# Four message-passing graph layers over 3125 nodes and 53125 edges

A Trainium2 kernel in raw Bass, and a series of changes to it. Each change is traced through the code, then its result is given.

After set-up, the kernel runs as a sequence of blocks that form node passes and edge passes. A typical node pass walks `NW` = 25 windows of up to 128 nodes with `over_windows`: the scalar engine normalises rows, the tensor engine transposes and multiplies them, and the results are written to a DRAM table. An edge pass walks `NT` = 440 tiles in groups of `U` = 8 with `over_tiles`: gpsimd gathers table rows into `ring`, the vector engine builds one-hot matrices `oh` from the local destinations `dl`, the tensor engine multiplies them into PSUM, and the vector engine adds each product to its window's accumulator. The attention layer has an extra pass over `nI` groups that finds each node's largest score with a scan over transposed scores. Order between and within engines comes from semaphores with cumulative counts, and `wait_at_least` leaves out a wait whose value is a Python integer not above zero.

## The inputs

The reference program's inputs, by name, type and shape:

~~~text
x: float32 [3125, 256]
src: int32 [53125]
dst: int32 [53125]
edge_attr_10: float32 [53125, 10]
edge_attr_4: float32 [53125, 4]
edge_weight: float32 [53125]
L0_gnn_w_00_0: float32 [64, 64]
L0_gnn_w_11_0: float32 [64, 64]
L0_gnn_w_01_1: float32 [64, 64]
L0_gnn_w_10_1: float32 [64, 64]
L0_gnn_fc_w1: float32 [10, 64]
L0_gnn_fc_w2: float32 [64, 1]
L1_gnn_W1: float32 [512, 512]
L1_gnn_b1: float32 [512]
L1_gnn_W2: float32 [512, 256]
L1_gnn_b2: float32 [256]
L2_gnn_W: float32 [256, 256]
L2_gnn_att_src: float32 [8, 32]
L2_gnn_att_dst: float32 [8, 32]
L2_gnn_bias: float32 [256]
L2_gnn_ln_gamma: float32 [256]
L2_gnn_ln_beta: float32 [256]
L3_gnn_epsilon: float32 [1, 1]
L3_gnn_w1: float32 [512, 256]
L3_gnn_b1: float32 [512]
L3_gnn_g1: float32 [512]
L3_gnn_beta1: float32 [512]
L3_gnn_w2: float32 [256, 512]
L3_gnn_b2: float32 [256]
L3_gnn_g2: float32 [256]
L3_gnn_beta2: float32 [256]
~~~

## The kernel

This version passes the check below. Parts that the changes do not touch are left out, as marked.

~~~python
from contextlib import ExitStack
import numpy as np
import concourse.bass as bass
import concourse.mybir as mybir
F32 = mybir.dt.float32
I32 = mybir.dt.int32
ALU = mybir.AluOpType
ACT = mybir.ActivationFunctionType
AX = mybir.AxisListType
DVE_ONLY = (mybir.EngineType.DVE,)
PE_ONLY = (mybir.EngineType.PE,)
SP_ONLY = (mybir.EngineType.SP,)
P = 128
N, D = 3125, 256
E = 53125
NW = -(-N // P)
LAST = N - (NW - 1) * P
U = 8
NT = 440
assert NT % U == 0 and NT * P >= E + NW * (P - 1)
ER = 125
EC = E // ER
MUL = 64
HID = 512
HEADS, CH = 8, 32
RB, RS = 10, 12
EG = -(-EC // RS)
EB = 4
assert ER * EC == E and EG % EB == 0
REC = 7
SRC, DST, EWT, COEF = 0, 1, 2, 3
A0 = 5 * P
ACCW = A0 + 4
FAR = 1.0e6
BIG = 1.0e30
EPS = 1e-5
SLOPE = 0.2
C_RAD = float(np.float32(1.679177) / 8.0 / np.sqrt(2.0 * MUL) / 4.0)
def wait_at_least(eng, sem, value):
    if not isinstance(value, int) or value > 0:
        eng.wait_ge(sem, value)
def wait_alone(eng, sem, value, waited):
    if not isinstance(value, int) or value > 0:
        eng.wait_ge(sem, value)
        eng.sem_inc(waited, 1)
def over_tiles(eng, step):
    for u in range(U):
        step(u, u, 0)
    with eng.Fori(1, NT // U) as it:
        for u in range(U):
            step(it * U + u, u, it)
def over_windows(eng, step):
    step(0, 0, 0)
    step(1, 1, 0)
    with eng.Fori(1, NW // 2) as i:
        step(i * 2, 0, i)
        step(i * 2 + 1, 1, i)
    step(NW - 1, 0, NW // 2)
class Chain:
    def __init__(self, eng, sem, at=0):
        self.eng, self.sem, self.at = eng, sem, at
    def link(self, ins):
        ins.then_inc(self.sem, 1)
        self.at = self.at + 1
        self.eng.wait_ge(self.sem, self.at)
def one(ap):
    return ap.rearrange("p a f -> p (a f)")
def gnn_kernel(nc, x, src, dst, attr10, attr4, ew, w00, w11, w01, w10, fc1, fc2, W1, b1, W2, b2,
               gW, att_s, att_d, gbias, ggam, gbet, eps3, w1, b31, g1, be1, w2, b32, g2, be2, out):
    with ExitStack() as ctx:
        def sb(name, shape, dt=F32):
            return ctx.enter_context(nc.sbuf_tensor(name, shape, dt))
        def sem(name):
            return ctx.enter_context(nc.semaphore(name))
        rec_d = nc.dram_tensor("rec_d", (E + P, REC), F32, kind="Internal").ap()
        tab0 = nc.dram_tensor("tab0", (N, D), F32, kind="Internal").ap()
        tab1 = nc.dram_tensor("tab1", (N, HID), F32, kind="Internal").ap()
        tab2 = nc.dram_tensor("tab2", (N, D + HEADS), F32, kind="Internal").ap()
        tab2a = nc.dram_tensor("tab2a", (N, HEADS), F32, kind="Internal").ap()
        tab3 = nc.dram_tensor("tab3", (N, D), F32, kind="Internal").ap()
# ... lines 81 to 89 left out
        plan = sb("plan", [P, NT + 2 * U], I32)
        first = plan[0:1, 0:NT]
        win = plan[32:33, :]
        idx = sb("idx", [P, U], I32)
        dl = sb("dl", [P, U])
        co = sb("co", [P, U, 4])
        oh = sb("oh", [P, U, P])
        ohk = sb("ohk", [P, 2, 4, P])
        stage = sb("stage", [P, 2, ACCW])
        turned = sb("turned", [P, 2, A0])
        ident = sb("ident", [P, P])
        iota_n = sb("iota_n", [P, P])
        iota_i = sb("iota_i", [P, P], I32)
# ... lines 103 to 112 left out
        ps = ctx.enter_context(nc.psum_tensor("ps", [P, 8, 512], F32))
        def by_window(table):
            return table[0:(NW - 1) * P, :].rearrange("(w p) f -> p w f", p=P)
        def store_rows(eng, table, w, rows_ap, s):
            if isinstance(w, int) and w == NW - 1:
                eng.dma_start(table[w * P:N, :], rows_ap[0:LAST, :]).then_inc(s, 16)
            else:
                eng.dma_start(table[bass.ds(w * P, P), :], rows_ap).then_inc(s, 16)
        a10 = big[0:ER, 0:EG * RS * RB]
        o = EG * RS * RB
# ... lines 123 to 136 left out
        S = accf[:, o:o + NW + 1]; o += NW + 1
# ... lines 138 to 164 left out
            def _(sp):
                sp.wait_ge(s_set, 4)
                sp.dma_start(a10[:, 0:EC * RB], attr10.rearrange("(p j) c -> p (j c)", p=ER)).then_inc(s_in, 16)
                sp.dma_start(a4, attr4.rearrange("(p j) c -> p (j c)", p=ER)).then_inc(s_in, 16)
                sp.dma_start(ewn, ew.rearrange("(p j) -> p j", p=ER)).then_inc(s_in, 16)
                sp.dma_start(srci, src.rearrange("(p j) -> p j", p=ER)).then_inc(s_in, 16)
                sp.dma_start(dsti, dst.rearrange("(p j) -> p j", p=ER)).then_inc(s_in, 16)
                sp.dma_start(xs[:, 0:NW - 1, :], by_window(x)).then_inc(s_in, 16)
                sp.dma_start(xs[0:LAST, NW - 1, :], x[(NW - 1) * P:N, :]).then_inc(s_in, 16)
                sp.wait_ge(s_in, 7 * 16)
# ... lines 175 to 211 left out
            def _(pool):
                pool.iota(iota_i[:, :], [[1, P]], base=0, channel_multiplier=0).then_inc(s_p, 1)
                pool.iota(tile_i, [[1, NT]], base=0, channel_multiplier=0).then_inc(s_p, 1)
                pool.memset(ident[:, :], 0.0).then_inc(s_p, 1)
                pool.wait_ge(s_p, 3)
                pool.affine_select(out=ident[:, :], in_=ident[:, :], compare_op=ALU.not_equal, fill=1.0,
                                   base=0, pattern=[[-1, P]], channel_multiplier=1).then_inc(s_p, 1)
        nB = EG // EB
        with nc.Block() as block:
            @block.vector
            def _(dve):
# ... lines 223 to 248 left out
                dve.wait_ge(s_planp, 2)
                ch.link(dve.tensor_tensor(tile_f, ps[:, 7, 0:NT], i128, ALU.add))
                dve.tensor_scalar(first[0:1, :], tile_f[0:1, :], float(E), None, ALU.min).then_inc(s_plan, 1)
                dve.wait_ge(s_planp, 3)
                ch.link(dve.tensor_scalar(w128[:, :], ps[:, 7, 0:NT], float(P * (NW - 1)), None, ALU.min))
                dve.tensor_scalar(win[0:1, U:U + NT], w128[32:33, :], 1.0 / P, None, ALU.mult).then_inc(s_plan, 1)
                with dve.Fori(0, nB) as it:
                    dve.wait_ge(s_radk, it)
                    dve.tensor_copy(blk, a10[:, bass.ds(it * (EB * RS * RB), EB * RS * RB)]).then_inc(s_blk, 1)
                    dve.wait_ge(s_blkT, it + 1)
                    dve.tensor_copy(blkT.rearrange("p (b e) -> p b e", e=P)[:, :, 0:ER],
                                    ps[0:RS * RB, 0, :].rearrange("p (b e) -> p b e", e=P)[:, :, 0:ER]).then_inc(s_cpT, 1)
                    dve.wait_ge(s_rad, it + 1)
                    dve.tensor_scalar(rad[:, bass.ds(it * (EB * RS), EB * RS)], ps[0:ER, 7, 0:EB * RS],
                                      C_RAD, None, ALU.mult).then_inc(s_radk, 1)
                dve.wait_ge(s_radk, nB)
                dve.tensor_tensor(recn[:, :, COEF:COEF + 4], a4.rearrange("p (j c) -> p j c", c=4),
                                  rad[:, 0:EC].rearrange("p (j o) -> p j o", o=1).to_broadcast([ER, EC, 4]),
                                  ALU.mult).then_inc(s_recr, 1)
            @block.tensor
            def _(pe):
                pe.wait_ge(s_plan, 1)
                nc.tensor.matmul(ps[:, 7, 64:64 + NW + 1], ones[0:ER, :], cnt, start=True, stop=True).then_inc(s_planp, 1)
                pe.wait_ge(s_plan, 2)
                nc.tensor.matmul(ps[:, 7, 0:NT], dlb[0:NW, :], Mt[0:NW, :], start=True, stop=True).then_inc(s_planp, 1)
                pe.wait_ge(s_plan, 3)
                nc.tensor.matmul(ps[:, 7, 0:NT], c128[0:NW, :], Mt[0:NW, :], start=True, stop=True).then_inc(s_planp, 1)
                pe.wait_ge(s_plan, 4)
                with pe.Fori(0, nB) as it:
                    pe.wait_ge(s_blk, it + 1)
                    for b in range(EB):
                        t = nc.tensor.transpose(ps[0:RS * RB, 0, P * b:P * b + ER], blk[:, RS * RB * b:RS * RB * (b + 1)],
                                                ident[0:ER, 0:ER])
                    t.then_inc(s_blkT, 1)
                    pe.wait_ge(s_cpT, it + 1)
                    for b in range(EB):
                        for j in range(6):
# ... lines 286 to 288 left out
                            if k % 4 == 3:
                                t.then_inc(s_h, 1)
                    for b in range(EB):
                        for j in range(6):
                            k = 6 * b + j
                            if k % 4 == 0:
                                pe.wait_ge(s_silu, it * 6 + k // 4 + 1)
                            t = nc.tensor.matmul(ps[0:ER, 7, 2 * k:2 * k + 2], hid[:, P * k:P * k + ER], fw2,
                                                 start=True, stop=True)
                    t.then_inc(s_rad, 1)
            @block.scalar
            def _(act):
                with act.Fori(0, nB) as it:
                    for q in range(6):
                        act.wait_ge(s_h, it * 6 + q + 1)
                        v = ps[:, 1 + q, :].rearrange("p (b e) -> p b e", e=P)[:, :, 0:ER]
                        act.activation(hid[:, 512 * q:512 * (q + 1)].rearrange("p (b e) -> p b e", e=P)[:, :, 0:ER],
                                       v, ACT.Silu, scale=float(1.0 / np.sqrt(10.0))).then_inc(s_silu, 1)
            @block.sync
            def _(sp):
                sp.wait_ge(s_recr, 1)
                sp.dma_start(rec_d[0:E, :].rearrange("(p j) c -> p (j c)", p=ER),
                             recn.rearrange("p j c -> p (j c)")).then_inc(s_recw, 16)
                sp.dma_start(rec_d[E:E + P, :], padr).then_inc(s_recw, 16)
                sp.wait_ge(s_recw, 32)
# ... lines 314 to 342 left out
        with nc.Block() as block:
            @block.vector
            def _(dve):
                norm_stats(dve, nm, xs)
                def put(t, half, m, k, scale):
                    o_ = wB[MUL * half:MUL * (half + 1), t, :]
                    o_ = o_[:, 0:MUL] if m is None else o_[:, MUL:].rearrange("p (o m) -> p o m", m=3)[:, :, m]
# ... lines 350 to 361 left out
            def _(act):
                norm_root(act, nm)
                def step(w, u, i):
                    i = one(xs[:, bass.ds(w, 1), :])
                    o_ = one(hn[:, bass.ds(w, 1), :])
                    sc, bi = rstd[:, bass.ds(w, 1)], nbias[:, bass.ds(w, 1)]
                    act.activation(o_[:, 0:MUL], i[:, 0:MUL], ACT.Relu, bias=bi, scale=sc)
                    act.activation(o_[:, MUL:].rearrange("p (m o) -> p o m", m=3),
                                   i[:, MUL:].rearrange("p (o m) -> p o m", m=3),
                                   ACT.Relu, bias=bi, scale=sc).then_inc(s_h0, 1)
                over_windows(act, step)
            @block.gpsimd
            def _(pool):
                pool.memset(accf[:, 0:NW * ACCW], 0.0).then_inc(s_z0, 1)
                pool.wait_ge(s_z0, 1)
            @block.sync
            def _(sp):
                sp.wait_ge(s_h0, NW)
                sp.dma_start(by_window(tab0), hn[:, 0:NW - 1, :]).then_inc(s_t0, 16)
                sp.dma_start(tab0[(NW - 1) * P:N, :], hn[0:LAST, NW - 1, :]).then_inc(s_t0, 16)
                sp.wait_ge(s_t0, 32)
        s_g = [sem(f"gathered_{u}") for u in range(U)]
        s_idx = sem("sources")
        s_dl = sem("local_destinations")
        def gather_rows(pool, table, width, s_free, pas, s_rec=None):
            g0 = 16 * (NT // U) * pas
            def step(n, u, it):
                if u == 0 and s_rec is not None:
                    pool.wait_ge(s_rec, (it + 1) * (16 * U))
                if u % 4 == 0:
                    for k in range(4):
                        wait_at_least(pool, s_g[u + k], g0 + it * 16)
                    pool.tensor_copy(idx[:, u:u + 4], rec[:, bass.ds(n, 4), SRC]).then_inc(s_idx, 1)
                    wait_alone(pool, s_idx, pas * 2 * (NT // U) + it * 2 + u // 4 + 1, waited)
                wait_alone(pool, s_free, n + 1 - U, waited)
                pool.indirect_dma_start(ring[:, u, 0:width], None, table,
                                        bass.IndirectOffsetOnAxis(idx[:, u:u + 1], 0)).then_inc(s_g[u], 16)
            over_tiles(pool, step)
            for u in range(U):
                pool.wait_ge(s_g[u], g0 + 16 * (NT // U))
        def window_values(eng_only, n, lag):
            _, v = nc.values_load_multi_w_load_instructions(
                win[0:1, bass.ds(n + (U - lag), U)], engines=eng_only, min_val=0, max_val=NW - 1,
                skip_runtime_bounds_check_because="the plan clamps the window")
            return v
        def local_dst(dve, n, it, pas, s_oh, made):
            wait_at_least(dve, s_oh, made)
            dve.tensor_tensor(dl[:, :], rec[:, bass.ds(n, U), DST], w128[:, bass.ds(n, U)], ALU.subtract).then_inc(s_dl, 1)
            dve.wait_ge(s_dl, pas * (NT // U) + 1 + it)
        def sems(L, *names):
            return [sem(f"{L}_{k}") for k in names]
        s_rec, s_co, s_oh, s_ohk, s_mm, s_acc = sems(
            "e0", "records", "coef", "onehot", "scaled", "products", "added")
        pas = 0
        g0 = 16 * (NT // U) * pas
        with nc.Block() as block:
            @block.sync
            def _(sp):
                with sp.Fori(0, NT // U) as it:
                    _, v = nc.values_load_multi_w_load_instructions(
                        first[0:1, bass.ds(it * U, U)], engines=SP_ONLY, min_val=0, max_val=E,
                        skip_runtime_bounds_check_because="the plan clamps the first edge")
                    for u in range(U):
                        sp.dma_start(rec[:, bass.ds(it * U + u, 1), :].rearrange("p a f -> p (a f)"),
                                     rec_d[bass.ds(v[u], P), :]).then_inc(s_rec, 16)
                    wait_alone(sp, s_rec, (it + 1) * (16 * U), waited)
            @block.gpsimd
            def _(pool):
                gather_rows(pool, tab0, D, s_acc, pas, s_rec)
            @block.scalar
            def _(act):
                def step(n, u, it):
                    if u == 0:
                        act.wait_ge(s_rec, (it + 1) * (16 * U))
                        wait_at_least(act, s_ohk, n)
                        act.activation(co[:, :, :], rec[:, bass.ds(n, U), COEF:COEF + 4], ACT.Copy).then_inc(s_co, 1)
                        act.wait_ge(s_co, it + 1)
                    act.wait_ge(s_oh, n + 1)
                    wait_at_least(act, s_mm, n - 1)
                    for k in range(4):
                        last = act.activation(ohk[:, u % 2, k, :], oh[:, u, :], ACT.Copy, scale=co[:, u, k:k + 1])
                    last.then_inc(s_ohk, 1)
                over_tiles(act, step)
            @block.vector
            def _(dve):
                state = {}
                def add(m, u):
                    dve.wait_ge(s_mm, m + 1)
                    wait_at_least(dve, s_acc, m)
                    a = one(acc0[:, bass.ds(state["w"][(u + 1) % U], 1), 0:A0 + 1])
                    p = ps[:, 2 * (u % 2):2 * (u % 2) + 2, :].rearrange("p b f -> p (b f)")[:, 0:A0 + 1]
                    dve.tensor_tensor(a, a, p, ALU.add).then_inc(s_acc, 1)
                def step(n, u, it):
                    if u == 0:
                        dve.wait_ge(s_rec, (it + 1) * (16 * U))
                        local_dst(dve, n, it, pas, s_oh, n)
                        state["w"] = window_values(DVE_ONLY, n, 1)
                    wait_at_least(dve, s_mm, n + 1 - U)
                    dve.tensor_scalar(oh[:, u, :], iota_n[:, :], dl[:, u:u + 1], None, ALU.is_equal).then_inc(s_oh, 1)
                    if not isinstance(n, int) or n >= 1:
                        add(n - 1, (u - 1) % U)
                over_tiles(dve, step)
                state["w"] = window_values(DVE_ONLY, NT, 1)
                add(NT - 1, U - 1)
            @block.tensor
            def _(pe):
                def step(n, u, it):
                    pe.wait_ge(s_ohk, n + 1)
                    pe.wait_ge(s_g[u], g0 + 16 + it * 16)
                    wait_at_least(pe, s_acc, n - 1)
                    k, b = ohk[:, u % 2], 2 * (u % 2)
                    h = ring[:, u, 0:D]
                    h4 = h.rearrange("p (m o) -> p m o", m=4)
                    mm = nc.tensor.matmul
                    mm(ps[:, b, 0:D], k[:, 0, :], h, start=True, stop=True)
                    for m in range(1, 4):
                        o_ = ps[:, b, D + P * (m - 1):D + P * m] if m < 3 else ps[:, b + 1, 0:P]
                        mm(o_, k[:, m, :], h4[:, 0:m + 1:m, :], start=True, stop=True)
                    mm(ps[:, b + 1, P:P + 1], oh[:, u, :], ones[:, 0:1], start=True, stop=True).then_inc(s_mm, 1)
                over_tiles(pe, step)
        deg = sb("deg", [P, NW])
        s_cp, s_tp, s_tk, s_mm, s_x, s_deg = sems("p0", "sums_kept", "turned", "turned_kept", "products", "added", "degree")
        with nc.Block() as block:
            @block.scalar
            def _(act):
                def step(w, u, i):
                    wait_at_least(act, s_tp, w - 1)
                    act.activation(stage[:, u, 0:A0], one(acc0[:, bass.ds(w, 1), 0:A0]), ACT.Copy).then_inc(s_cp, 1)
                over_windows(act, step)
            @block.tensor
# ... lines 492 to 507 left out
            def _(dve):
                dve.tensor_copy(deg[:, :], acc0[:, :, A0]).then_inc(s_deg, 1)
                def step(w, u, i):
                    dve.wait_ge(s_tp, w + 1)
                    wait_at_least(dve, s_mm, w - 1)
                    dve.tensor_copy(turned[:, u, :], ps[:, 2 * u:2 * u + 2, :].rearrange("p b f -> p (b f)")[:, 0:A0]).then_inc(s_tk, 1)
                    dve.wait_ge(s_mm, w + 1)
                    xw = one(xs[:, bass.ds(w, 1), :])
                    dve.tensor_tensor(xw, xw, ps[:, 4 + u, 0:D], ALU.add).then_inc(s_x, 1)
# ... lines 517 to 523 left out
        V = big[:, :].rearrange("p (w f) -> p w f", f=HID)
# ... lines 525 to 535 left out
        with nc.Block() as block:
# ... lines 537 to 541 left out
                def step(w, u, i):
                    sp.wait_ge(s_uk, w + 1)
                    store_rows(sp, tab1, w, ring[:, u, :], s_st[u])
# ... lines 545 to 549 left out
            def _(dve):
# ... lines 551 to 556 left out
                def step(w, u, i):
                    dve.wait_ge(s_t, w + 1)
                    wait_at_least(dve, s_mm, w - 1)
                    dve.tensor_copy(turned[:, u, 0:D], ps[:, u, 0:D]).then_inc(s_tk, 1)
                    dve.wait_ge(s_mm, w + 1)
                    dve.tensor_tensor(one(V[:, bass.ds(w, 1), :]), ps[:, 4 + u, :], b1r, ALU.add).then_inc(s_vk, 1)
                over_windows(dve, step)
                dve.wait_ge(s_wd, 3)
            @block.scalar
            def _(act):
                norm_root(act, nm)
                def keep(w, u, i):
                    act.wait_ge(s_mm, w + 1)
                    wait_at_least(act, s_st[u], i * 16)
                    act.activation(ring[:, u, :], ps[:, 2 + u, :], ACT.Copy).then_inc(s_uk, 1)
                def step(w, u, i):
                    wait_at_least(act, s_t, w - 1)
                    act.activation(stage[:, u, 0:D], one(xs[:, bass.ds(w, 1), :]), ACT.Relu,
                                   bias=nbias[:, bass.ds(w, 1)], scale=rstd[:, bass.ds(w, 1)]).then_inc(s_h, 1)
                    if not isinstance(w, int) or w >= 1:
                        keep(w - 1, 1 - u, i - 1 + u)
                over_windows(act, step)
                keep(NW - 1, 0, NW // 2)
            @block.gpsimd
            def _(pool):
                accumulate_clear(pool, s_z, HID)
            @block.tensor
            def _(pe):
                pe.wait_ge(s_wd, 1)
                def step(w, u, i):
                    pe.wait_ge(s_h, w + 1)
                    wait_at_least(pe, s_tk, w - 1)
                    for k in range(2):
                        last = nc.tensor.transpose(ps[:, u, P * k:P * (k + 1)], stage[:, u, P * k:P * (k + 1)], ident[:, :])
                    last.then_inc(s_t, 1)
                    pe.wait_ge(s_tk, w + 1)
                    wait_at_least(pe, s_uk, w - 1)
                    wait_at_least(pe, s_vk, w - 1)
                    for b, weights in ((2, W1r[:, 2:4, :]), (4, Wd)):
                        for k in range(2):
                            last = nc.tensor.matmul(ps[:, b + u, :], turned[:, u, P * k:P * (k + 1)], weights[:, k, :],
                                                    start=(k == 0), stop=(k == 1))
                    last.then_inc(s_mm, 1)
                over_windows(pe, step)
        def lagged(n, lag):
            return not isinstance(n, int) or n >= lag
        s_oh, s_t, s_tk, s_x, s_za, s_z, s_q, s_acc = sems(
            "e1", "onehot", "turned", "turned_kept", "expanded", "hidden_sum", "hidden",
            "products", "added")
        pas = 1
        g0 = 16 * (NT // U) * pas
        with nc.Block() as block:
            @block.gpsimd
            def _(pool):
                gather_rows(pool, tab1, HID, s_za, pas)
            @block.scalar
            def _(act):
                def relu(m, u):
                    act.wait_ge(s_za, m + 1)
                    z = turned[:, u % 2, 0:HID]
                    act.activation(z, z, ACT.Relu).then_inc(s_z, 1)
                def step(n, u, it):
                    act.wait_ge(s_t, n + 1)
                    wait_at_least(act, s_x, n - 1)
                    act.activation(ohk[:, u % 2, 0, :], ps[:, u % 2, 0:P], ACT.Copy).then_inc(s_tk, 1)
                    if lagged(n, 1):
                        relu(n - 1, (u - 1) % U)
# ... lines 624 to 626 left out
            def _(dve):
                state = {}
                def hidden(m, u, it):
                    dve.wait_ge(s_x, m + 1)
                    dve.wait_ge(s_g[u], g0 + 16 + it * 16)
                    wait_at_least(dve, s_q, m - 1)
                    dve.tensor_tensor(turned[:, u % 2, 0:HID], ps[:, 2 + u % 2, :], ring[:, u, :], ALU.add).then_inc(s_za, 1)
                def add(m, u):
                    dve.wait_ge(s_q, m + 1)
                    wait_at_least(dve, s_acc, m)
                    a = one(acc[:, bass.ds(state["w"][(u + 3) % U], 1), 0:HID])
                    dve.tensor_tensor(a, a, ps[:, 4 + u % 2, :], ALU.add).then_inc(s_acc, 1)
                def step(n, u, it):
                    if u == 0:
                        local_dst(dve, n, it, pas, s_oh, n)
                        state["w"] = window_values(DVE_ONLY, n, 3)
                    wait_at_least(dve, s_q, n + 1 - U)
                    dve.tensor_scalar(oh[:, u, :], iota_n[:, :], dl[:, u:u + 1], None, ALU.is_equal).then_inc(s_oh, 1)
                    if lagged(n, 1):
                        hidden(n - 1, (u - 1) % U, it if u else it - 1)
                    if lagged(n, 3):
                        add(n - 3, (u - 3) % U)
# ... lines 649 to 678 left out
        with nc.Block() as block:
            @block.sync
            def _(sp):
                sp.dma_start(b2r, bcast_row(b2, D)).then_inc(s_w, 16)
                sp.wait_ge(s_w, 16)
            @block.scalar
            def _(act):
                def step(w, u, i):
                    wait_at_least(act, s_tp, w - 1)
                    act.activation(stage[:, u, 0:HID], one(acc[:, bass.ds(w, 1), 0:HID]), ACT.Copy).then_inc(s_cp, 1)
                over_windows(act, step)
            @block.tensor
# ... lines 691 to 720 left out
        GA = D + 2 * HEADS
        gWa = wts[:, 0:2 * GA].rearrange("p (k f) -> p k f", k=2)
        attr_ = rows[:, 0:2 * D].rearrange("p (s f) -> p s f", s=2)
        h2 = big[:, 0:NW * GA].rearrange("p (w f) -> p w f", f=GA)
        MA = sb("MA", [P, NW, 2 * HEADS])
        Mx = sb("Mx", [P, NW, HEADS])
        sm = sb("sm", [P, NW, HEADS])
        nm = 2
        s_w, s_wa, s_ch, s_h, s_t, s_tk, s_mm, s_vk, s_st, s_z = sems(
            "n2", "weights", "scores_weights", "chain", "rows", "turned", "turned_kept", "products",
            "rows_kept", "stored", "cleared")
        with nc.Block() as block:
            @block.sync
            def _(sp):
                sp.dma_start(gWa[:, :, 0:D], gW.rearrange("(k p) f -> p k f", p=P)).then_inc(s_w, 16)
                sp.dma_start(attr_[:, 0, :], bcast_row(att_s.rearrange("h c -> (h c)"), D)).then_inc(s_w, 16)
                sp.dma_start(attr_[:, 1, :], bcast_row(att_d.rearrange("h c -> (h c)"), D)).then_inc(s_w, 16)
                def step(w, u, i):
                    sp.wait_ge(s_vk, w + 1)
                    store_rows(sp, tab2, w, one(h2[:, bass.ds(w, 1), 0:D + HEADS]), s_st)
                    store_rows(sp, tab2a, w, one(h2[:, bass.ds(w, 1), D:D + HEADS]), s_st)
                over_windows(sp, step)
                sp.wait_ge(s_st, 32 * NW)
            @block.vector
            def _(dve):
                norm_stats(dve, nm, xs)
                dve.wait_ge(s_w, 48)
                ch = Chain(dve, s_ch)
                for k in range(2):
                    for s in range(2):
                        ch.link(dve.tensor_tensor(turned[:, 0, 0:D], gWa[:, k, 0:D], attr_[:, s, :], ALU.mult))
                        ch.link(dve.tensor_reduce(gWa[:, k, D + HEADS * s:D + HEADS * (s + 1)],
                                                  turned[:, 0, 0:D].rearrange("p (h c) -> p h c", c=CH), AX.X, ALU.add))
                dve.memset(Mx[:, :, :], -BIG).then_inc(s_wa, 1)
                def step(w, u, i):
                    dve.wait_ge(s_t, w + 1)
                    wait_at_least(dve, s_mm, w - 1)
                    dve.tensor_copy(turned[:, u, 0:D], ps[:, u, 0:D]).then_inc(s_tk, 1)
                    dve.wait_ge(s_mm, w + 1)
                    dve.tensor_copy(one(h2[:, bass.ds(w, 1), :]), ps[:, 2 + u, 0:GA]).then_inc(s_vk, 1)
                over_windows(dve, step)
                dve.wait_ge(s_vk, NW)
            @block.scalar
            def _(act):
                norm_root(act, nm)
                def step(w, u, i):
                    wait_at_least(act, s_t, w - 1)
                    act.activation(stage[:, u, 0:D], one(xs[:, bass.ds(w, 1), :]), ACT.Relu,
                                   bias=nbias[:, bass.ds(w, 1)], scale=rstd[:, bass.ds(w, 1)]).then_inc(s_h, 1)
                over_windows(act, step)
            @block.gpsimd
            def _(pool):
                accumulate_clear(pool, s_z, D + HEADS)
            @block.tensor
            def _(pe):
                pe.wait_ge(s_wa, 1)
                def step(w, u, i):
                    pe.wait_ge(s_h, w + 1)
                    wait_at_least(pe, s_tk, w - 1)
                    for k in range(2):
                        last = nc.tensor.transpose(ps[:, u, P * k:P * (k + 1)], stage[:, u, P * k:P * (k + 1)], ident[:, :])
                    last.then_inc(s_t, 1)
                    pe.wait_ge(s_tk, w + 1)
                    wait_at_least(pe, s_vk, w - 1)
                    for k in range(2):
                        last = nc.tensor.matmul(ps[:, 2 + u, 0:GA], turned[:, u, P * k:P * (k + 1)], gWa[:, k, :],
                                                start=(k == 0), stop=(k == 1))
                    last.then_inc(s_mm, 1)
                over_windows(pe, step)
        TH = U * HEADS
# ... lines 791 to 806 left out
        with nc.Block() as block:
            @block.gpsimd
            def _(pool):
                gather_rows(pool, tab2a, HEADS, s_as2, pas)
            @block.scalar
            def _(act):
                with act.Fori(0, nI) as it:
                    for u in range(U):
                        act.wait_ge(s_g[u], g0 + 16 + it * 16)
                    act.wait_ge(s_t, it)
                    act.activation(as8.rearrange("p (u h) -> p u h", u=U), ring[:, :, 0:HEADS], ACT.Copy).then_inc(s_as2, U)
                    act.wait_ge(s_as2, it * U + U)
                    act.sem_inc(s_as, 1)
                    act.wait_ge(s_t, it + 1)
                    act.wait_ge(s_fl, it)
                    act.activation(stage[0:TH, 1, 0:2 * P], ps[0:TH, 0, 0:2 * P], ACT.Copy).then_inc(s_tk, 1)
                    act.wait_ge(s_ft, it + 1)
                    act.activation(fl.rearrange("p (u s h) -> p s u h", s=2, h=HEADS),
                                   ps[:, 1, 0:2 * TH].rearrange("p (s u h) -> p s u h", s=2, h=HEADS),
                                   ACT.Copy).then_inc(s_fk, 1)
            @block.vector
            def _(dve):
                dve.memset(rst[:, 0:1], -BIG)
                dve.memset(lst[:, P - 1:P], 1.0).then_inc(s_set, 1)
                dve.wait_ge(s_set, 1)
                with dve.Fori(0, nI) as it:
                    local_dst(dve, it * U, it, pas, s_oh, it)
                    dve.wait_ge(s_t, it)
                    dve.tensor_copy(dlx.rearrange("p (u h) -> p u h", u=U),
                                    dl[:, :].rearrange("p (u o) -> p u o", o=1).to_broadcast([P, U, HEADS])).then_inc(s_dx, 1)
                    dve.wait_ge(s_mm, it)
                    for u in range(U):
                        last = dve.tensor_scalar(oh[:, u, :], iota_n[:, :], dl[:, u:u + 1], None, ALU.is_equal)
                    last.then_inc(s_oh, 1)
                    dve.wait_ge(s_tk, it + 1)
                    dve.wait_ge(s_ft, it)
                    ch = Chain(dve, s_ch, at=it * 3)
                    ch.link(dve.tensor_tensor(lst[:, 0:P - 1], dT[:, 1:P], dT[:, 0:P - 1], ALU.not_equal))
                    ch.link(dve.tensor_scalar(rst[:, 1:P], lst[:, 0:P - 1], -BIG, None, ALU.mult))
                    ch.link(dve.tensor_tensor_scan(run, rst, aT, -BIG, ALU.add, ALU.max))
                    dve.tensor_tensor(run, run, lst, ALU.mult).then_inc(s_fl, 1)
                    v = window_values(DVE_ONLY, it * U, 0)
                    dve.wait_ge(s_mm, it + 1)
# ... lines 850 to 852 left out
                    dve.wait_ge(s_m1, it + 1)
                    dve.tensor_tensor(m3, m3, p4[:, :, 0, :], ALU.add).then_inc(s_m2, 1)
                    dve.wait_ge(s_m2, it + 1)
                    for u in range(U):
                        m = one(Mx[:, bass.ds(v[u], 1), :])
                        dve.tensor_tensor(m, m, m3[:, u, :], ALU.max).then_inc(s_mx, 1)
                        dve.wait_ge(s_mx, it * U + u + 1)
                ch = Chain(dve, s_ch, at=3 * nI)
                ch.link(dve.tensor_tensor(sm[:, :, :], Mx[:, :, :], h2[:, :, D:D + HEADS], ALU.max))
                ch.link(dve.tensor_tensor(sm[:, :, :], sm[:, :, :], h2[:, :, D + HEADS:GA], ALU.add))
                ch.link(dve.scalar_tensor_tensor(MA[:, :, 0:HEADS], sm[:, :, :], SLOPE, sm[:, :, :], ALU.mult, ALU.max))
                ch.link(dve.tensor_copy(MA[:, :, HEADS:], h2[:, :, D + HEADS:GA]))
            @block.tensor
            def _(pe):
                with pe.Fori(0, nI) as it:
                    pe.wait_ge(s_as, it + 1)
                    pe.wait_ge(s_dx, it + 1)
                    wait_alone(pe, s_tk, it, waited)
                    nc.tensor.transpose(ps[0:TH, 0, 0:P], as8, ident[:, :])
                    nc.tensor.transpose(ps[0:TH, 0, P:2 * P], dlx, ident[:, :]).then_inc(s_t, 1)
                    pe.wait_ge(s_fl, it + 1)
                    wait_alone(pe, s_fk, it, waited)
                    nc.tensor.transpose(ps[:, 1, 0:TH], run, ident[0:TH, 0:TH])
                    nc.tensor.transpose(ps[:, 1, TH:2 * TH], lst, ident[0:TH, 0:TH]).then_inc(s_ft, 1)
                    pe.wait_ge(s_fk, it + 1)
                    pe.wait_ge(s_oh, it + 1)
                    pe.wait_ge(s_m2, it)
                    for u in range(U):
                        last = nc.tensor.matmul(ps[:, 2, 16 * u:16 * u + 16], oh[:, u, :], fl[:, 16 * u:16 * u + 16],
                                                start=True, stop=True)
                    last.then_inc(s_mm, 1)
        GQ = D + HEADS
        msg = sb("msg", [P, 2, GQ])
        ee = sb("ee", [P, 4, HEADS])
        s_oh, s_t, s_tk, s_x, s_ch, s_e, s_p, s_m, s_q, s_acc = sems(
            "e2", "onehot", "turned", "turned_kept", "expanded", "chain", "exponent", "weights",
            "message", "products", "added")
        pas = 3
        g0 = 16 * (NT // U) * pas
        with nc.Block() as block:
            @block.gpsimd
            def _(pool):
                gather_rows(pool, tab2, GQ, s_m, pas)
            @block.scalar
            def _(act):
# ... lines 898 to 901 left out
                def step(n, u, it):
                    act.wait_ge(s_t, n + 1)
                    wait_at_least(act, s_x, n - 1)
                    act.activation(ohk[:, u % 2, 0, :], ps[:, u % 2, 0:P], ACT.Copy).then_inc(s_tk, 1)
                    if lagged(n, 1):
                        weights(n - 1, (u - 1) % U)
# ... lines 908 to 927 left out
                def add(m, u):
                    dve.wait_ge(s_q, m + 1)
                    wait_at_least(dve, s_acc, m)
                    a = one(acc[:, bass.ds(state["w"][(u + 4) % U], 1), 0:GQ])
                    dve.tensor_tensor(a, a, ps[:, 4 + u % 2, 0:GQ], ALU.add).then_inc(s_acc, 1)
# ... lines 933 to 984 left out
            def _(sp):
                for row, src_ in ((gb, gbias), (gg, ggam), (gB, gbet)):
                    sp.dma_start(row, bcast_row(src_, D)).then_inc(s_w, 16)
                sp.wait_ge(s_w, 48)
            @block.scalar
            def _(act):
                act.wait_ge(s_s, 1)
                act.activation(sm[:, :, :], sm[:, :, :], ACT.Exp).then_inc(s_p, 1)
                norm_root(act, 3)
                with act.Fori(0, NW) as w:
                    ow = one(o2[:, bass.ds(w, 1), :])
                    act.activation(ow, ow, ACT.Identity, bias=nbias[:, bass.ds(w, 1)],
                                   scale=rstd[:, bass.ds(w, 1)]).then_inc(s_n, 1)
# ... lines 998 to 1027 left out
            def _(sp):
                sp.dma_start(w1n, w1.rearrange("(r p) f -> p r f", p=P)).then_inc(s_w, 16)
                sp.dma_start(w2n, w2.rearrange("(r p) f -> p r f", p=P)).then_inc(s_w, 16)
                sp.dma_start(epsn[:, :], eps3.to_broadcast([P, 1])).then_inc(s_w, 16)
                sp.wait_ge(s_h, NW)
                sp.dma_start(by_window(tab3), hn[:, 0:NW - 1, :]).then_inc(s_st, 16)
                sp.dma_start(tab3[(NW - 1) * P:N, :], hn[0:LAST, NW - 1, :]).then_inc(s_st, 16)
                sp.wait_ge(s_st, 32)
            @block.vector
            def _(dve):
                norm_stats(dve, nm, xs)
                for g in range(2):
                    dve.wait_ge(s_t, 2 * g + 1)
                    dve.tensor_copy(w1T[:, g, :], ps[:, 2 * g, :]).then_inc(s_tk, 1)
                    dve.wait_ge(s_t, 2 * g + 2)
                    dve.tensor_copy(w2T[:, 2 * g:2 * g + 2, :].rearrange("p k f -> p (k f)"), ps[:, 2 * g + 1, :]).then_inc(s_tk, 1)
                dve.wait_ge(s_tk, 4)
# ... lines 1045 to 1058 left out
            def _(act):
                norm_root(act, nm)
                with act.Fori(0, NW) as w:
                    act.activation(one(hn[:, bass.ds(w, 1), :]), one(xs[:, bass.ds(w, 1), :]), ACT.Relu,
                                   bias=nbias[:, bass.ds(w, 1)], scale=rstd[:, bass.ds(w, 1)]).then_inc(s_h, 1)
            @block.gpsimd
            def _(pool):
                accumulate_clear(pool, s_z, D)
# ... lines 1067 to 1072 left out
            def _(pool):
                gather_rows(pool, tab3, D, s_acc, pas)
# ... lines 1075 to 1077 left out
                def add(m, u):
                    dve.wait_ge(s_q, m + 1)
                    wait_at_least(dve, s_acc, m)
                    a = one(acc[:, bass.ds(state["w"][(u + 2) % U], 1), 0:D])
                    dve.tensor_tensor(a, a, ps[:, u % 2, 0:D], ALU.add).then_inc(s_acc, 1)
# ... lines 1083 to 1098 left out
            def _(pe):
                def step(n, u, it):
                    pe.wait_ge(s_oh, n + 1)
                    pe.wait_ge(s_g[u], g0 + 16 + it * 16)
                    wait_at_least(pe, s_acc, n - 1)
                    nc.tensor.matmul(ps[:, u % 2, 0:D], oh[:, u, :], ring[:, u, 0:D], start=True, stop=True).then_inc(s_q, 1)
                over_tiles(pe, step)
# ... lines 1106 to 1110 left out
            def _(sp):
                for row, src_ in ((r0, b31), (r1, g1), (r2, be1)):
                    sp.dma_start(row, bcast_row(src_, HID)).then_inc(s_w, 16)
                sp.wait_ge(s_w, 48)
# ... lines 1115 to 1122 left out
                def step(w, u, i):
                    wait_at_least(dve, s_t, w - 1)
                    dve.scalar_tensor_tensor(stage[:, u, 0:D], one(hn[:, bass.ds(w, 1), :]), epsn[:, 0:1],
                                             one(acc[:, bass.ds(w, 1), 0:D]), ALU.mult, ALU.add).then_inc(s_g0, 1)
                    if lagged(w, 1):
                        biased(w - 1, 1 - u)
# ... lines 1129 to 1133 left out
            def _(act):
                def step(w, u, i):
                    act.wait_ge(s_t, w + 1)
                    wait_at_least(act, s_mm, w - 1)
                    act.activation(turned[:, u, 0:D], ps[:, u, 0:D], ACT.Copy).then_inc(s_tk, 1)
                over_windows(act, step)
                norm_root(act, 5)
# ... lines 1141 to 1161 left out
            def _(sp):
                for row, src_ in ((c0, b32), (c1, g2), (c2, be2)):
                    sp.dma_start(row, bcast_row(src_, D)).then_inc(s_w, 16)
                sp.wait_ge(s_w, 48)
# ... lines 1166 to 1174 left out
                def step(w, u, i):
                    norm(w, u)
                    if lagged(w, 1):
                        relu(w - 1, 1 - u)
# ... lines 1179 to 1224 left out
                def step(w, u, i):
                    turn(w, u)
                    if lagged(w, 1):
                        products(w - 1, 1 - u)
# ... lines 1229 to 1233 left out
            def _(act):
                with act.Fori(0, NW) as w:
                    yw = one(y2[:, bass.ds(w, 1), :])
                    act.activation(yw, yw, ACT.Identity, bias=nbias[:, bass.ds(w, 1)],
                                   scale=rstd[:, bass.ds(w, 1)]).then_inc(s_n, 1)
# ... lines 1239 to 1251 left out
            def _(sp):
                def step(w, u, i):
                    sp.wait_ge(s_o, w + 1)
                    store_rows(sp, out, w, one(xs[:, bass.ds(w, 1), :]), s_out)
                over_windows(sp, step)
                sp.wait_ge(s_out, 16 * NW)
_INS = ["x", "src", "dst", "edge_attr_10", "edge_attr_4", "edge_weight",
# ... lines 1259 to 1263 left out
def kernel(**inputs):
# ... lines 1265 to 1268 left out
    for name in _INS:
        a = np.ascontiguousarray(inputs[name])
        arrays[f"in_{name}"] = a
        args.append(nc.dram_tensor(f"in_{name}", a.shape, mybir.dt.from_np(a.dtype), kind="ExternalInput").ap())
    out = nc.dram_tensor("out_x", (N, D), F32, kind="ExternalOutput").ap()
# ... lines 1274 to 1277 left out
~~~

## The check

Each version is built for the chip and then run in the instruction-level simulator with its race detector on. The run must end, and the outputs must be finite and agree with the reference within bounds. A version can fail by a data race (a PSUM bank conflict among them), a semaphore race, a deadlock, NaN or inf, wrong values, a read of memory that it has not written, or a refusal by the build. The simulator fills memory that was never written with NaN and refuses most reads of bytes that still belong to an earlier tile.

## Change 1, to the kernel above

~~~diff
--- before.py
+++ after.py
@@ -726,9 +726,10 @@
         Mx = sb("Mx", [P, NW, HEADS])
         sm = sb("sm", [P, NW, HEADS])
         nm = 2
-        s_w, s_wa, s_ch, s_h, s_t, s_tk, s_mm, s_vk, s_st, s_z = sems(
+        s_w, s_wa, s_ch, s_h, s_t, s_tk, s_mm, s_uk, s_vk, s_st, s_z = sems(
             "n2", "weights", "scores_weights", "chain", "rows", "turned", "turned_kept", "products",
-            "rows_kept", "stored", "cleared")
+            "table_kept", "rows_kept", "stored", "cleared")
+        s_st = [s_st, sem("n2_stored_1")]
         with nc.Block() as block:
             @block.sync
             def _(sp):
@@ -736,11 +737,12 @@
                 sp.dma_start(attr_[:, 0, :], bcast_row(att_s.rearrange("h c -> (h c)"), D)).then_inc(s_w, 16)
                 sp.dma_start(attr_[:, 1, :], bcast_row(att_d.rearrange("h c -> (h c)"), D)).then_inc(s_w, 16)
                 def step(w, u, i):
-                    sp.wait_ge(s_vk, w + 1)
-                    store_rows(sp, tab2, w, one(h2[:, bass.ds(w, 1), 0:D + HEADS]), s_st)
-                    store_rows(sp, tab2a, w, one(h2[:, bass.ds(w, 1), D:D + HEADS]), s_st)
+                    sp.wait_ge(s_uk, w + 1)
+                    store_rows(sp, tab2, w, ring[:, u, 0:D + HEADS], s_st[u])
+                    store_rows(sp, tab2a, w, ring[:, u, D:D + HEADS], s_st[u])
                 over_windows(sp, step)
-                sp.wait_ge(s_st, 32 * NW)
+                sp.wait_ge(s_st[0], 32 * (NW // 2 + 1))
+                sp.wait_ge(s_st[1], 32 * (NW // 2))
             @block.vector
             def _(dve):
                 norm_stats(dve, nm, xs)
@@ -763,11 +765,18 @@
             @block.scalar
             def _(act):
                 norm_root(act, nm)
+                def keep(w, u, i):
+                    act.wait_ge(s_mm, w + 1)
+                    wait_at_least(act, s_st[u], i * 32)
+                    act.activation(ring[:, u, 0:D + HEADS], ps[:, 2 + u, 0:D + HEADS], ACT.Copy).then_inc(s_uk, 1)
                 def step(w, u, i):
                     wait_at_least(act, s_t, w - 1)
                     act.activation(stage[:, u, 0:D], one(xs[:, bass.ds(w, 1), :]), ACT.Relu,
                                    bias=nbias[:, bass.ds(w, 1)], scale=rstd[:, bass.ds(w, 1)]).then_inc(s_h, 1)
+                    if lagged(w, 1):
+                        keep(w - 1, 1 - u, i - 1 + u)
                 over_windows(act, step)
+                keep(NW - 1, 0, NW // 2)
             @block.gpsimd
             def _(pool):
                 accumulate_clear(pool, s_z, D + HEADS)
@@ -781,6 +790,7 @@
                         last = nc.tensor.transpose(ps[:, u, P * k:P * (k + 1)], stage[:, u, P * k:P * (k + 1)], ident[:, :])
                     last.then_inc(s_t, 1)
                     pe.wait_ge(s_tk, w + 1)
+                    wait_at_least(pe, s_uk, w - 1)
                     wait_at_least(pe, s_vk, w - 1)
                     for k in range(2):
                         last = nc.tensor.matmul(ps[:, 2 + u, 0:GA], turned[:, u, P * k:P * (k + 1)], gWa[:, k, :],
~~~

The change has the scalar engine copy each window's product from PSUM into `ring` and feeds the `tab2` and `tab2a` stores from there, counted by `s_uk` and two semaphores in `s_st`. Two things are to be checked: whether the scalar and vector reads of `ps[:, 2 + u]` may proceed without an order between them, and whether `keep` overwrites a `ring` slot only after both its stores have landed.

The products of window `w` land in `ps[:, 2 + u, 0:GA]`, with `GA` = 272, so even windows use bank 2 and odd windows bank 3, on all 128 partitions. The vector engine copies them after `dve.wait_ge(s_mm, w + 1)`. The new `keep` reads 264 columns of the same bank after `act.wait_ge(s_mm, w + 1)`. One increment of `s_mm` releases both. The scalar block never waits on `s_vk` and the vector block never waits on `s_uk`; only the tensor engine waits on both, before it rewrites the bank. Nothing orders the two reads. The Trainium skill's page on PSUM forbids two engines in one bank and quadrant at once, a scalar read against a vector read included.

A window that is number `i` in its slot, counted from 0, makes `keep` wait for `s_st[u]` at `i * 32`. Each earlier window of the slot issues two stores of 16, and its own stores wait for `s_uk`, so all of those earlier stores have landed. The final waits match 13 even and 12 odd windows. The slots hold; the unordered reads of `ps[:, 2 + u]` are a data race.

Verdict: it fails with a data race.

Result: the version failed with a data race.

~~~text
PsumBankConflict: PSUM bank conflict (core 0): Activation READ(ps) and the earlier DVE READ(ps) both use PSUM bank 2, partitions 0-31, and nothing orders them: the earlier instruction is DVE instruction #2713 and engine Activation is only synchronized with DVE instructions through #2712. Two engines may not access one 2048-byte PSUM bank within the same 32-partition quadrant at the same time, reads included and whether or not their bytes overlap (here partitions 0-127 on DVE and 0-127 on Activation): the bank is one single-ported RAM per partition and the hardware does not arbitrate. On trn2 the NEFF runs to completion and NRT reports TRAINIUM_NC_ERROR_TYPE_PSUM_COLLISION (NRT_EXEC_COMPLETED_WITH_ERR, code 1004), a colliding read can return corrupted data and a colliding Activation or DVE write is mostly dropped; measured for every pairing of a PE write, an Activation read or write and a DVE read or write in one block, clean across quadrants and across banks. Order the two with a semaphore wait, or put them on different banks. (neuron-cc's scheduler fences such pairs, in a pass concourse does not run; Tile serializes the accesses to each PSUM bank.)
[cut]
~~~

## Change 2, to the kernel above

~~~diff
--- before.py
+++ after.py
@@ -49,6 +49,10 @@
     with eng.Fori(1, NT // U) as it:
         for u in range(U):
             step(it * U + u, u, it)
+def over_bodies(eng, count, step):
+    step(0)
+    with eng.Fori(1, count) as it:
+        step(it)
 def over_windows(eng, step):
     step(0, 0, 0)
     step(1, 1, 0)
@@ -252,8 +256,8 @@
                 dve.wait_ge(s_planp, 3)
                 ch.link(dve.tensor_scalar(w128[:, :], ps[:, 7, 0:NT], float(P * (NW - 1)), None, ALU.min))
                 dve.tensor_scalar(win[0:1, U:U + NT], w128[32:33, :], 1.0 / P, None, ALU.mult).then_inc(s_plan, 1)
-                with dve.Fori(0, nB) as it:
-                    dve.wait_ge(s_radk, it)
+                def body(it):
+                    wait_at_least(dve, s_radk, it)
                     dve.tensor_copy(blk, a10[:, bass.ds(it * (EB * RS * RB), EB * RS * RB)]).then_inc(s_blk, 1)
                     dve.wait_ge(s_blkT, it + 1)
                     dve.tensor_copy(blkT.rearrange("p (b e) -> p b e", e=P)[:, :, 0:ER],
@@ -261,6 +265,7 @@
                     dve.wait_ge(s_rad, it + 1)
                     dve.tensor_scalar(rad[:, bass.ds(it * (EB * RS), EB * RS)], ps[0:ER, 7, 0:EB * RS],
                                       C_RAD, None, ALU.mult).then_inc(s_radk, 1)
+                over_bodies(dve, nB, body)
                 dve.wait_ge(s_radk, nB)
                 dve.tensor_tensor(recn[:, :, COEF:COEF + 4], a4.rearrange("p (j c) -> p j c", c=4),
                                   rad[:, 0:EC].rearrange("p (j o) -> p j o", o=1).to_broadcast([ER, EC, 4]),
@@ -274,7 +279,7 @@
                 pe.wait_ge(s_plan, 3)
                 nc.tensor.matmul(ps[:, 7, 0:NT], c128[0:NW, :], Mt[0:NW, :], start=True, stop=True).then_inc(s_planp, 1)
                 pe.wait_ge(s_plan, 4)
-                with pe.Fori(0, nB) as it:
+                def body(it):
                     pe.wait_ge(s_blk, it + 1)
                     for b in range(EB):
                         t = nc.tensor.transpose(ps[0:RS * RB, 0, P * b:P * b + ER], blk[:, RS * RB * b:RS * RB * (b + 1)],
@@ -296,14 +301,16 @@
                             t = nc.tensor.matmul(ps[0:ER, 7, 2 * k:2 * k + 2], hid[:, P * k:P * k + ER], fw2,
                                                  start=True, stop=True)
                     t.then_inc(s_rad, 1)
-            @block.scalar
-            def _(act):
-                with act.Fori(0, nB) as it:
+                over_bodies(pe, nB, body)
+            @block.scalar
+            def _(act):
+                def body(it):
                     for q in range(6):
                         act.wait_ge(s_h, it * 6 + q + 1)
                         v = ps[:, 1 + q, :].rearrange("p (b e) -> p b e", e=P)[:, :, 0:ER]
                         act.activation(hid[:, 512 * q:512 * (q + 1)].rearrange("p (b e) -> p b e", e=P)[:, :, 0:ER],
                                        v, ACT.Silu, scale=float(1.0 / np.sqrt(10.0))).then_inc(s_silu, 1)
+                over_bodies(act, nB, body)
             @block.sync
             def _(sp):
                 sp.wait_ge(s_recr, 1)
@@ -810,31 +817,32 @@
                 gather_rows(pool, tab2a, HEADS, s_as2, pas)
             @block.scalar
             def _(act):
-                with act.Fori(0, nI) as it:
+                def body(it):
                     for u in range(U):
                         act.wait_ge(s_g[u], g0 + 16 + it * 16)
-                    act.wait_ge(s_t, it)
+                    wait_at_least(act, s_t, it)
                     act.activation(as8.rearrange("p (u h) -> p u h", u=U), ring[:, :, 0:HEADS], ACT.Copy).then_inc(s_as2, U)
                     act.wait_ge(s_as2, it * U + U)
                     act.sem_inc(s_as, 1)
                     act.wait_ge(s_t, it + 1)
-                    act.wait_ge(s_fl, it)
+                    wait_at_least(act, s_fl, it)
                     act.activation(stage[0:TH, 1, 0:2 * P], ps[0:TH, 0, 0:2 * P], ACT.Copy).then_inc(s_tk, 1)
                     act.wait_ge(s_ft, it + 1)
                     act.activation(fl.rearrange("p (u s h) -> p s u h", s=2, h=HEADS),
                                    ps[:, 1, 0:2 * TH].rearrange("p (s u h) -> p s u h", s=2, h=HEADS),
                                    ACT.Copy).then_inc(s_fk, 1)
+                over_bodies(act, nI, body)
             @block.vector
             def _(dve):
                 dve.memset(rst[:, 0:1], -BIG)
                 dve.memset(lst[:, P - 1:P], 1.0).then_inc(s_set, 1)
                 dve.wait_ge(s_set, 1)
-                with dve.Fori(0, nI) as it:
+                def body(it):
                     local_dst(dve, it * U, it, pas, s_oh, it)
-                    dve.wait_ge(s_t, it)
+                    wait_at_least(dve, s_t, it)
                     dve.tensor_copy(dlx.rearrange("p (u h) -> p u h", u=U),
                                     dl[:, :].rearrange("p (u o) -> p u o", o=1).to_broadcast([P, U, HEADS])).then_inc(s_dx, 1)
-                    dve.wait_ge(s_mm, it)
+                    wait_at_least(dve, s_mm, it)
                     for u in range(U):
                         last = dve.tensor_scalar(oh[:, u, :], iota_n[:, :], dl[:, u:u + 1], None, ALU.is_equal)
                     last.then_inc(s_oh, 1)
@@ -857,6 +865,7 @@
                         m = one(Mx[:, bass.ds(v[u], 1), :])
                         dve.tensor_tensor(m, m, m3[:, u, :], ALU.max).then_inc(s_mx, 1)
                         dve.wait_ge(s_mx, it * U + u + 1)
+                over_bodies(dve, nI, body)
                 ch = Chain(dve, s_ch, at=3 * nI)
                 ch.link(dve.tensor_tensor(sm[:, :, :], Mx[:, :, :], h2[:, :, D:D + HEADS], ALU.max))
                 ch.link(dve.tensor_tensor(sm[:, :, :], sm[:, :, :], h2[:, :, D + HEADS:GA], ALU.add))
@@ -864,7 +873,7 @@
                 ch.link(dve.tensor_copy(MA[:, :, HEADS:], h2[:, :, D + HEADS:GA]))
             @block.tensor
             def _(pe):
-                with pe.Fori(0, nI) as it:
+                def body(it):
                     pe.wait_ge(s_as, it + 1)
                     pe.wait_ge(s_dx, it + 1)
                     wait_alone(pe, s_tk, it, waited)
@@ -876,11 +885,12 @@
                     nc.tensor.transpose(ps[:, 1, TH:2 * TH], lst, ident[0:TH, 0:TH]).then_inc(s_ft, 1)
                     pe.wait_ge(s_fk, it + 1)
                     pe.wait_ge(s_oh, it + 1)
-                    pe.wait_ge(s_m2, it)
+                    wait_at_least(pe, s_m2, it)
                     for u in range(U):
                         last = nc.tensor.matmul(ps[:, 2, 16 * u:16 * u + 16], oh[:, u, :], fl[:, 16 * u:16 * u + 16],
                                                 start=True, stop=True)
                     last.then_inc(s_mm, 1)
+                over_bodies(pe, nI, body)
         GQ = D + HEADS
         msg = sb("msg", [P, 2, GQ])
         ee = sb("ee", [P, 4, HEADS])
~~~

The change adds `over_bodies`, which emits the first pass outside the loop, and uses it for the `nB` and `nI` loops, with several waits turned into `wait_at_least`. Two things are to be checked: whether each wait left as `wait_ge`, such as that on `s_ft`, is valid with a literal 0, and whether the semaphore counts continue correctly from the peeled pass into the loop.

`over_bodies` calls `step(0)` with a Python integer and then runs `Fori(1, count)`. In the peeled call the printed waits whose value is `it` go through `wait_at_least` or `wait_alone`, which emit nothing for 0, with one exception: `dve.wait_ge(s_ft, it)`. That one asks a semaphore that counts up from 0 to be at least 0, so it is met on arrival; the loop from 0 made the same comparison on its first trip. Waits such as `it + 1`, `it * 6 + q + 1` and `it * U + U` start at 1 or more and stay.

Vector, tensor and scalar engines each call `over_bodies` once for `nB` and once for `nI`. `nB` is 36 / 4 = 9, and one peeled pass with trips 1 to 8 gives the nine increments for `dve.wait_ge(s_radk, nB)`. The peeled `nI` pass leaves `s_ch` at 3, `s_as2` and `s_mx` at 8 and `s_ft` at 1. Trip 1 starts its `Chain` at 3, waits for `s_as2` at 16 and `s_ft` at 1, and counts `s_mx` on from 9. Each engine runs its passes in the same order, and the waits left out ordered nothing. With its wait, `wait_alone` also leaves out one increment of `waited`, on which no printed line waits.

Verdict: it passes the check.

Result: the version passed the check.

## Change 3, on top of change 2

~~~diff
--- before.py
+++ after.py
@@ -60,6 +60,8 @@
         step(i * 2, 0, i)
         step(i * 2 + 1, 1, i)
     step(NW - 1, 0, NW // 2)
+def lagged(n, lag):
+    return not isinstance(n, int) or n >= lag
 class Chain:
     def __init__(self, eng, sem, at=0):
         self.eng, self.sem, self.at = eng, sem, at
@@ -97,6 +99,7 @@
         idx = sb("idx", [P, U], I32)
         dl = sb("dl", [P, U])
         co = sb("co", [P, U, 4])
+        c0t = sb("c0t", [P, U])
         oh = sb("oh", [P, U, P])
         ohk = sb("ohk", [P, 2, 4, P])
         stage = sb("stage", [P, 2, ACCW])
@@ -417,10 +420,11 @@
             dve.wait_ge(s_dl, pas * (NT // U) + 1 + it)
         def sems(L, *names):
             return [sem(f"{L}_{k}") for k in names]
-        s_rec, s_co, s_oh, s_ohk, s_mm, s_acc = sems(
-            "e0", "records", "coef", "onehot", "scaled", "products", "added")
+        s_rec, s_co, s_c0, s_oh, s_o0, s_ohk, s_mm, s_acc = sems(
+            "e0", "records", "coef", "coef0", "onehot", "scaled0", "scaled", "products", "added")
         pas = 0
         g0 = 16 * (NT // U) * pas
+        ohc = big[:, 0:4 * 4 * P].rearrange("p (b k n) -> p b k n", b=4, k=4)
         with nc.Block() as block:
             @block.sync
             def _(sp):
@@ -444,9 +448,9 @@
                         act.activation(co[:, :, :], rec[:, bass.ds(n, U), COEF:COEF + 4], ACT.Copy).then_inc(s_co, 1)
                         act.wait_ge(s_co, it + 1)
                     act.wait_ge(s_oh, n + 1)
-                    wait_at_least(act, s_mm, n - 1)
-                    for k in range(4):
-                        last = act.activation(ohk[:, u % 2, k, :], oh[:, u, :], ACT.Copy, scale=co[:, u, k:k + 1])
+                    wait_at_least(act, s_mm, n - 3)
+                    for k in range(1, 4):
+                        last = act.activation(ohc[:, u % 4, k, :], oh[:, u, :], ACT.Copy, scale=co[:, u, k:k + 1])
                     last.then_inc(s_ohk, 1)
                 over_tiles(act, step)
             @block.vector
@@ -455,28 +459,35 @@
                 def add(m, u):
                     dve.wait_ge(s_mm, m + 1)
                     wait_at_least(dve, s_acc, m)
-                    a = one(acc0[:, bass.ds(state["w"][(u + 1) % U], 1), 0:A0 + 1])
-                    p = ps[:, 2 * (u % 2):2 * (u % 2) + 2, :].rearrange("p b f -> p (b f)")[:, 0:A0 + 1]
+                    a = one(acc0[:, bass.ds(state["w"][(u + 3) % U], 1), 0:A0 + 1])
+                    p = ps[:, 2 * (u % 4):2 * (u % 4) + 2, :].rearrange("p b f -> p (b f)")[:, 0:A0 + 1]
                     dve.tensor_tensor(a, a, p, ALU.add).then_inc(s_acc, 1)
                 def step(n, u, it):
                     if u == 0:
                         dve.wait_ge(s_rec, (it + 1) * (16 * U))
                         local_dst(dve, n, it, pas, s_oh, n)
-                        state["w"] = window_values(DVE_ONLY, n, 1)
-                    wait_at_least(dve, s_mm, n + 1 - U)
+                        wait_at_least(dve, s_o0, n)
+                        dve.tensor_copy(c0t[:, :], rec[:, bass.ds(n, U), COEF]).then_inc(s_c0, 1)
+                        dve.wait_ge(s_c0, it + 1)
+                        state["w"] = window_values(DVE_ONLY, n, 3)
+                    wait_at_least(dve, s_mm, n - 3)
                     dve.tensor_scalar(oh[:, u, :], iota_n[:, :], dl[:, u:u + 1], None, ALU.is_equal).then_inc(s_oh, 1)
-                    if not isinstance(n, int) or n >= 1:
-                        add(n - 1, (u - 1) % U)
+                    dve.tensor_scalar(ohc[:, u % 4, 0, :], iota_n[:, :], dl[:, u:u + 1], c0t[:, u:u + 1],
+                                      ALU.is_equal, ALU.mult).then_inc(s_o0, 1)
+                    if lagged(n, 3):
+                        add(n - 3, (u - 3) % U)
                 over_tiles(dve, step)
-                state["w"] = window_values(DVE_ONLY, NT, 1)
-                add(NT - 1, U - 1)
+                state["w"] = window_values(DVE_ONLY, NT, 3)
+                for k in (3, 2, 1):
+                    add(NT - k, U - k)
             @block.tensor
             def _(pe):
                 def step(n, u, it):
+                    pe.wait_ge(s_o0, n + 1)
                     pe.wait_ge(s_ohk, n + 1)
                     pe.wait_ge(s_g[u], g0 + 16 + it * 16)
-                    wait_at_least(pe, s_acc, n - 1)
-                    k, b = ohk[:, u % 2], 2 * (u % 2)
+                    wait_at_least(pe, s_acc, n - 3)
+                    k, b = ohc[:, u % 4], 2 * (u % 4)
                     h = ring[:, u, 0:D]
                     h4 = h.rearrange("p (m o) -> p m o", m=4)
                     mm = nc.tensor.matmul
@@ -605,8 +616,6 @@
                                                     start=(k == 0), stop=(k == 1))
                     last.then_inc(s_mm, 1)
                 over_windows(pe, step)
-        def lagged(n, lag):
-            return not isinstance(n, int) or n >= lag
         s_oh, s_t, s_tk, s_x, s_za, s_z, s_q, s_acc = sems(
             "e1", "onehot", "turned", "turned_kept", "expanded", "hidden_sum", "hidden",
             "products", "added")
@@ -847,7 +856,7 @@
                         last = dve.tensor_scalar(oh[:, u, :], iota_n[:, :], dl[:, u:u + 1], None, ALU.is_equal)
                     last.then_inc(s_oh, 1)
                     dve.wait_ge(s_tk, it + 1)
-                    dve.wait_ge(s_ft, it)
+                    wait_at_least(dve, s_ft, it)
                     ch = Chain(dve, s_ch, at=it * 3)
                     ch.link(dve.tensor_tensor(lst[:, 0:P - 1], dT[:, 1:P], dT[:, 0:P - 1], ALU.not_equal))
                     ch.link(dve.tensor_scalar(rst[:, 1:P], lst[:, 0:P - 1], -BIG, None, ALU.mult))
~~~

The change deepens the first edge pass to four buffers, `ohc` in `big` and four PSUM bank pairs, moves coefficient 0's scaling to the vector engine, and delays `add` to three tiles. Two things are to be checked: whether `local_dst` rewrites `dl` only after the `ohc` instructions reading it are known complete, and whether the part of `big` under `ohc` holds nothing still needed.

Each tile now has two vector instructions that read `dl[:, u:u + 1]`: the one writing `oh`, counted by `s_oh`, and after it the one writing `ohc[:, u % 4, 0, :]`, counted by `s_o0`. At `u == 0` the call `local_dst(dve, n, it, pas, s_oh, n)` waits for `s_oh` at `n` and rewrites all eight columns of `dl`. That count is reached when the `oh` instruction of the previous group's `u` = 7 completes, one instruction before the `ohc` instruction of that tile. The `add` in between waits for `s_mm` at `n - 3`, which vouches for `ohc` only up to tile `n - 4`. `wait_at_least(dve, s_o0, n)` is issued after `dl` is written.

The Trainium skill's page on PSUM calls the vector queue strict FIFO, so a chip starts that read and an `add` before the write; the broken rule is the check's, which wants a known completion.

`ohc` takes 4 * 4 * 128 = 2048 columns, inside the 4320 of `a10`, whose reads precede `dve.wait_ge(s_radk, nB)`. The printed lines of this pass name `big` only through `ohc`; whether a later pass still needs those columns rests on lines left out. The unordered write of `dl` is a data race.

Verdict: it fails with a data race.

Result: the version failed with a data race.

~~~text
RaceCondition: Single-core race (core 0)
WRITE(dl) without proper synchronization with prior op READ(dl) which is DVE instruction #163, but this WRITE is only synchronized with DVE instructions through #162.
Prior Instruction I-1131 : DVE TensorScalarPtr out=[dt.float32@big_set+1536:[[12800, 128], [1, 128]]] in=[dt.float32@iota_n_set:[[128, 128], [1, 128]], dt.float32@dl_set+7:[[8, 128], [1, 1]], dt.float32@c0t_set+7:[[8, 128], [1, 1]]] op0=AluOpType.is_equal reverse0=False op1=AluOpType.mult reverse1=False apply_transpose=False is_tensor_scalar_addr=False is_scalar_tensor_tensor=False is_tensor_tensor_scan=False negate_second_output=False  update:S[e0_scaled0]++1
[cut]
~~~
